# Matching destinations across all four columns of a block from the second message block on, with the match buffers moved from H into BD

A Trainium2 kernel in raw Bass, reviewed for correctness before it was run.

## The reference

~~~python
import numpy as np
import jax
import jax.numpy as jnp
def _softmax(x, axis=-1):
    return jax.nn.softmax(x, axis=axis)
def _gelu(x):
    return jax.nn.gelu(x, approximate=True)
def _silu(x):
    return jax.nn.silu(x)
def _sigmoid(x):
    return jax.nn.sigmoid(x)
def _layernorm(x, axis=-1, eps=1e-05):
    m = jnp.mean(x, axis=axis, keepdims=True)
    v = jnp.var(x, axis=axis, keepdims=True)
    return (x - m) / jnp.sqrt(v + eps)
def _scatter_add(tgt, idx, src, axis=0):
    return tgt.at[idx].add(src)
def _segment_sum(src, seg, n):
    return jax.ops.segment_sum(src, seg, n)
kernel_name = 'mk_gnn_preln_d2_gnn_r32_376f50'
def setup_inputs(seed: int=0):
    np.random.seed(seed)
    _w = jnp.asarray
    def _rec_inputs():
        import jax
        import jax.numpy as jnp
        _gk = jax.random.key(seed)
        x = -0.0002653 + 1 * jax.random.normal(jax.random.fold_in(_gk, 1), (50000, 128), jnp.float32)
        src = jax.random.randint(jax.random.fold_in(_gk, 2), (25000,), 0, 50000, jnp.int32)
        dst = jax.random.randint(jax.random.fold_in(_gk, 3), (25000,), 0, 50000, jnp.int32)
        _o = jnp.argsort(dst, stable=True)
        src = src[_o]
        dst = dst[_o]
        edge_attr_64 = 0.000189758 + 1.00013 * jax.random.normal(jax.random.fold_in(_gk, 12), (25000, 64), jnp.float32)
        return (x, src, dst, edge_attr_64)
    x, src, dst, edge_attr_64 = _rec_inputs()
    def _L0_gnn_setup():
        import jax, jax.numpy as jnp
        import numpy as np
        N, E, D_IN, H, D = (170000, 37500, 128, 4, 32)
        NEG_SLOPE = 0.2
        key = jax.random.key(seed)
        ks = jax.random.split(key, 8)
        x = jax.random.normal(ks[0], (N, D_IN), dtype=jnp.float32)
        W_embed = jax.random.normal(ks[1], (D_IN, H * D), dtype=jnp.float32) * (2.0 / (D_IN + H * D)) ** 0.5
        a_src = jax.random.normal(ks[2], (H, D), dtype=jnp.float32) * (2.0 / (1 + H * D)) ** 0.5
        a_dst = jax.random.normal(ks[3], (H, D), dtype=jnp.float32) * (2.0 / (1 + H * D)) ** 0.5
        W_lin = jax.random.normal(ks[4], (D_IN, H * D), dtype=jnp.float32) * (2.0 / (D_IN + H * D)) ** 0.5
        bias = jnp.zeros((H * D,), dtype=jnp.float32)
        src = jax.random.randint(ks[5], (E,), 0, N, dtype=jnp.int32)
        dst = jax.random.randint(ks[6], (E,), 0, N, dtype=jnp.int32)
        return {'x': x, 'W_embed': W_embed, 'a_src': a_src, 'a_dst': a_dst, 'W_lin': W_lin, 'bias': bias, 'src': src, 'dst': dst}
    _L0_gnn_all = _L0_gnn_setup()
    _L0_gnn_in = {k: v for k, v in _L0_gnn_all.items() if k in ('W_embed', 'a_src', 'a_dst', 'W_lin', 'bias')}
    del _L0_gnn_all
    def _L1_gnn_setup():
        import jax, jax.numpy as jnp
        import numpy as np
        N = 50000
        E = 25000
        D = 128
        BOND = 64
        key = jax.random.key(seed)
        ks = jax.random.split(key, 8)
        h = jax.random.normal(ks[0], (N, D), dtype=jnp.float32)
        edge_index = jax.random.randint(ks[1], (2, E), 0, N, dtype=jnp.int64)
        bond_emb = jax.random.normal(ks[2], (E, BOND), dtype=jnp.float32)
        lim1 = 1.0 / np.sqrt(2 * D + BOND)
        W1 = jax.random.uniform(ks[3], (2 * D + BOND, D), minval=-lim1, maxval=lim1, dtype=jnp.float32)
        b1 = jnp.zeros((D,), dtype=jnp.float32)
        lim2 = 1.0 / np.sqrt(D)
        W2 = jax.random.uniform(ks[4], (D, D), minval=-lim2, maxval=lim2, dtype=jnp.float32)
        b2 = jnp.zeros((D,), dtype=jnp.float32)
        lim3 = 1.0 / np.sqrt(BOND)
        Wa = jax.random.uniform(ks[5], (BOND, 1), minval=-lim3, maxval=lim3, dtype=jnp.float32)
        ba = jnp.zeros((1,), dtype=jnp.float32)
        return {'h': h, 'edge_index': edge_index, 'bond_emb': bond_emb, 'W1': W1, 'b1': b1, 'W2': W2, 'b2': b2, 'Wa': Wa, 'ba': ba}
    _L1_gnn_all = _L1_gnn_setup()
    _L1_gnn_in = {k: v for k, v in _L1_gnn_all.items() if k in ('W1', 'b1', 'W2', 'b2', 'Wa', 'ba')}
    del _L1_gnn_all
    return {'x': x, 'src': src, 'dst': dst, 'edge_attr_64': edge_attr_64, 'L0_gnn_W_embed': _L0_gnn_in['W_embed'], 'L0_gnn_a_src': _L0_gnn_in['a_src'], 'L0_gnn_a_dst': _L0_gnn_in['a_dst'], 'L0_gnn_W_lin': _L0_gnn_in['W_lin'], 'L0_gnn_bias': _L0_gnn_in['bias'], 'L1_gnn_W1': _L1_gnn_in['W1'], 'L1_gnn_b1': _L1_gnn_in['b1'], 'L1_gnn_W2': _L1_gnn_in['W2'], 'L1_gnn_b2': _L1_gnn_in['b2'], 'L1_gnn_Wa': _L1_gnn_in['Wa'], 'L1_gnn_ba': _L1_gnn_in['ba']}
def reference(x, src, dst, edge_attr_64, L0_gnn_W_embed, L0_gnn_a_src, L0_gnn_a_dst, L0_gnn_W_lin, L0_gnn_bias, L1_gnn_W1, L1_gnn_b1, L1_gnn_W2, L1_gnn_b2, L1_gnn_Wa, L1_gnn_ba):
    import jax
    import jax.numpy as jnp
    def _L0_gnn_ref(x, W_embed, a_src, a_dst, W_lin, bias, src, dst):
        import jax, jax.numpy as jnp
        import numpy as np
        N, E, D_IN, H, D = (170000, 37500, 128, 4, 32)
        NEG_SLOPE = 0.2
        n = x.shape[0]
        h = (x @ W_embed).reshape(n, H, D)
        dot_src = jnp.einsum('nhd,hd->nh', h, a_src)
        dot_dst = jnp.einsum('nhd,hd->nh', h, a_dst)
        z = dot_src[src] + dot_dst[dst]
        logit = jnp.where(z >= 0, z, NEG_SLOPE * z)
        m = jax.ops.segment_max(logit, dst, num_segments=n)
        e = jnp.exp(logit - m[dst])
        denom = jax.ops.segment_sum(e, dst, num_segments=n)
        prob = e / denom[dst]
        msg = h[src] * prob[:, :, None]
        out = jax.ops.segment_sum(msg, dst, num_segments=n)
        out = out.reshape(n, H * D)
        out = out + x @ W_lin
        out = out + bias[None, :]
        return out
    def _L1_gnn_ref(h, edge_index, bond_emb, W1, b1, W2, b2, Wa, ba):
        import jax, jax.numpy as jnp
        import numpy as np
        N = 50000
        E = 25000
        D = 128
        BOND = 64
        row, col = (edge_index[0], edge_index[1])
        bond_weights = jax.nn.sigmoid(bond_emb @ Wa + ba)
        messages = jnp.concatenate([h[row], h[col], bond_emb], axis=-1)
        messages = jax.nn.relu(messages @ W1 + b1) @ W2 + b2
        messages = messages * bond_weights
        h_new = jax.ops.segment_sum(messages, row, num_segments=h.shape[0])
        return h + h_new
    edge_index = jnp.stack([src, dst])
    h = jnp.maximum(_layernorm(x, axis=-1), 0.0)
    x = x + _L0_gnn_ref(h, L0_gnn_W_embed, L0_gnn_a_src, L0_gnn_a_dst, L0_gnn_W_lin, L0_gnn_bias, src, dst)
    h = jnp.maximum(_layernorm(x, axis=-1), 0.0)
    x = x + _L1_gnn_ref(h, edge_index, edge_attr_64, L1_gnn_W1, L1_gnn_b1, L1_gnn_W2, L1_gnn_b2, L1_gnn_Wa, L1_gnn_ba)
    return x
_drawn_inputs = setup_inputs
def setup_inputs(seed=0):
    import zlib
    import numpy as np
    out = dict(_drawn_inputs(seed))
    spreads = {'L0_gnn_bias': (0.0, 0.1), 'L1_gnn_b1': (0.0, 0.8), 'L1_gnn_b2': (0.0, 0.297)}
    factors = {'L0_gnn_a_src': 2.843, 'L0_gnn_a_dst': 8.0, 'L1_gnn_Wa': 4.585}
    for name, (base, spread) in spreads.items():
        noise = np.random.default_rng([zlib.crc32(name.encode()), seed]).standard_normal(out[name].shape)
        drawn = base * np.exp(spread * noise) if base else spread * noise
        out[name] = jnp.asarray(drawn.astype(out[name].dtype))
    for name, factor in factors.items():
        out[name] = (out[name] * factor).astype(out[name].dtype)
    return out
~~~

## The kernel before

This version passed the check below.

Parts that the change does not touch are left out, as marked.

~~~python
from contextlib import ExitStack
import concourse.bass as bass
from concourse import mybir
F32 = mybir.dt.float32
BF16 = mybir.dt.bfloat16
I32 = mybir.dt.int32
U8 = mybir.dt.uint8
ALU = mybir.AluOpType
ACT = mybir.ActivationFunctionType
AX_X = mybir.AxisListType.X
P = 128
D = 128
HEADS = 4
HD = D // HEADS
COLS_PER_IT = 4
ROWS = 8
NODES_PER_IT = P * ROWS
SLOPE = 0.2
EPS = 1e-5
BIG = 3.0e38
def gnn_program(nc, x, src, dst, bond, w_embed, a_src, a_dst, w_lin, bias0, w1, b1, w2, b2, wa, ba, out):
    N = x.shape[0]
    E = src.shape[0]
    BOND = bond.shape[1]
    COLS = -(-E // P)
    COLS += -COLS % COLS_PER_IT
    ITS = COLS // COLS_PER_IT
    FULL = E // COLS
    TAIL = E - FULL * COLS
    LAST = FULL
    assert FULL == P - 1 and 0 < TAIL < COLS and ITS % 2 == 1
    assert ITS == -(-N // NODES_PER_IT) and (NODES_PER_IT * ITS - N) % ROWS == 0
    PAD = N + P - 1
    def node0(it):
        return N - NODES_PER_IT if isinstance(it, int) and it == ITS - 1 else NODES_PER_IT * it
    def past(k):
        return not isinstance(k, int) or k > 0
    ROWS_OUT = N + 4 * P
    W = 2 * D
    halves = out.rearrange("n (s d) -> (n s) d", s=2)
    bonds2 = nc.dram_tensor("bond_rows", (2 * P * COLS, BOND), F32, kind="Internal").ap()
    bonds = bonds2[0:P * COLS, :]
    PIECES = 50
    assert E % PIECES == 0 and E // PIECES * BOND % P == 0
    ranked = nc.dram_tensor("ranked_edges", (P * COLS, 2), I32, kind="Internal").ap()
    spill = nc.dram_tensor("base_rows", (P, COLS * D), F32, kind="Internal").ap()
    ctx = ExitStack()
    with ctx:
        def sb(name, shape, dt=F32):
            return ctx.enter_context(nc.sbuf_tensor(name, shape, dt))
        def sem(name):
            return ctx.enter_context(nc.semaphore(name))
        ps = [ctx.enter_context(nc.psum_tensor(f"bank{i}", [P, 512], F32)) for i in range(8)]
        G4 = COLS_PER_IT
        HW = D + HEADS
        H = sb("H", [P, COLS * HW])
        H3 = H[:, :].rearrange("p (j w) -> p j w", w=HW)
        Z = H3[:, :, D:HW]
        BD = sb("BD", [P, COLS * BOND])
        XE = sb("XE", [P, 2, COLS_PER_IT, 2, D])
        XN = sb("XN", [P, 2, ROWS, D])
        R = sb("R", [P, 16, D])
        TS = sb("TS", [P, 2, 512])
        O = sb("O", [P, 2, ROWS, D])
        BS = sb("BS", [P, 2, COLS_PER_IT, D])
# ... lines 66 to 84 left out
        ZD = sb("ZD", [P, COLS, HEADS])
        sx = sb("sx", [P, 4, COLS_PER_IT], I32)
        ident = sb("ident", [P, P])
        ltri = sb("ltri", [P, 2 * P])
        utri = sb("utri", [P, P])
        ones = BD[:, 12032:12032 + P]
# ... lines 91 to 105 left out
        LN = 24
# ... lines 107 to 110 left out
        SPLIT = 112
        CH = 32
        NCH = P // CH
# ... lines 114 to 134 left out
        AHEAD = 3
        STOP = ITS + AHEAD
        XA = [t.rearrange("p (g q d) -> p g q d", g=G4, q=4) for t in (Nf, Of, Rw, Xf)]
# ... lines 138 to 209 left out
        def setup_gpsimd(pool):
            nc.gpsimd.memset(ones, 1.0).then_inc(tri_init, 1)
            pool.wait_ge(tri_init, 1)
            for t, pattern, mult, op in ((ident, [[-1, P]], 1, ALU.is_equal), (ltri[:, P:2 * P], [[-1, P]], 1, ALU.is_gt),
                                         (utri, [[1, P]], -1, ALU.is_gt)):
                nc.gpsimd.affine_select(out=t[:, 0:P], in_=ones, compare_op=op, fill=0.0, base=0,
                                        pattern=pattern, channel_multiplier=mult).then_inc(consts, 1)
            nc.gpsimd.memset(ltri[:, 0:P], 1.0).then_inc(consts, 1)
            nc.gpsimd.iota(spare[:, :], [[2 * P, G4]], base=2 * N + 1, channel_multiplier=2,
                           allow_small_or_imprecise_dtypes=True).then_inc(consts, 1)
# ... lines 220 to 245 left out
        def setup_tensor(pe):
            pe.wait_ge(consts, 4)
            pe.wait_ge(checked, 1)
            nc.tensor.matmul(ps[0][:, 0:1], ltri[:, 0:P], down[:, :], start=True, stop=True).then_inc(summed, 1)
        def setup_vector(dve):
            links = [0]
# ... lines 252 to 291 left out
            with dve.If(dve.value_load(unsorted[0:1, 0:1]) > 0):
# ... lines 293 to 304 left out
                with dve.Fori(0, COLS) as j:
# ... lines 306 to 312 left out
                    for c in range(NCH):
                        keys = H[:, c * CH * COLS:(c + 1) * CH * COLS]
                        before = ltri[:, P + c * CH:P + (c + 1) * CH].rearrange("p (q o) -> p q o", o=1).to_broadcast([P, CH, COLS])
                        chain_j(nc.vector.scalar_tensor_tensor(hit, keys, k, ltri[:, 0:1].to_broadcast([P, CH * COLS]),
                                                               ALU.is_lt, ALU.mult, accum_out=count[:, c, bass.ds(j, 1)]))
                        chain_j(nc.vector.scalar_tensor_tensor(hit3, keys.rearrange("p (q j) -> p q j", j=COLS), k, before,
# ... lines 319 to 361 left out
        def upto(it, last):
            return not isinstance(it, int) or it <= last
        run = ZD[:, :, :]
        s_shift, s_exp = sem("sm_shifted"), sem("sm_exp")
# ... lines 366 to 371 left out
        OT = [BD[:, u * 3072:(u + 1) * 3072].rearrange("p (g w) -> p g w", g=G4) for u in range(4)]
# ... lines 373 to 439 left out
        def rows_vector(dve):
# ... lines 441 to 523 left out
            MOST = COLS - 2 * G4
# ... lines 525 to 534 left out
            PIECE = 4 * G4
# ... lines 536 to 769 left out
        HR, TAILROW = BD[:, 8192:8448], BD[:, 8448:8576]
        DG = [BD[:, 8704 + u * 512:9216 + u * 512].rearrange("p (c q) -> p c q", q=P) for u in range(4)]
        TW, JOIN = BD[:, 10752:10752 + HW], BD[:, 10884:10884 + D]
# ... lines 773 to 779 left out
        work = Xf.rearrange("p (s h q) -> p s h q", s=2, q=256)
        sc_done = [sem(f"sc_done{u}") for u in range(4)]
        st_h = [sem(f"sc_kept{u}") for u in range(4)]
        (sc_x1, sc_var, sc_std, sc_norm, sc_h1, sc_rows, sc_chain, sc_carry, sc_heads, sc_tail, sc_tailrow) = (
# ... lines 784 to 789 left out
        FETCH = 4
# ... lines 791 to 819 left out
        def sums_vector(dve):
            PRE = 3
            STEPS = 10
# ... lines 823 to 825 left out
            def body(it, u, k):
# ... lines 827 to 837 left out
                def step(c):
                    j = it * G4 + c
                    left_of = col(j if isinstance(it, int) and j == 0 else j - 1)
                    mark(nc.vector.scalar_tensor_tensor(H[:, col(j)], H[:, left_of], same[:, bass.ds(j, 1)], H[:, col(j)],
                                                        ALU.mult, ALU.add))
                need(0)
                mark(nc.vector.tensor_tensor(h3, h3, pv, ALU.mult))
                if before:
                    dve.wait_ge(sc_std, it)
                    mark(nc.vector.reciprocal(rstd[:, prev, 0:G4], std[:, prev, 0:G4]))
                else:
                    mark(nc.vector.memset(rstd[:, prev, 0:G4], 0.0))
                need(2)
                step(0)
                if before:
                    mark(nc.vector.tensor_tensor(rstd[:, prev, 0:G4], rstd[:, prev, 0:G4], emask[:, bass.ds(it * G4 - G4, G4)],
                                                 ALU.mult))
                else:
                    mark(nc.vector.memset(nmr[:, prev, 0:G4], 0.0))
                if more:
                    mark(nc.vector.reciprocal(rec[:, par, :, :], run[:, after, :]))
                else:
                    mark(nc.vector.memset(rec[:, par, :, :], 0.0))
                need(5)
                step(1)
                if before:
                    nc.vector.scalar_tensor_tensor(nmr[:, prev, 0:G4], mean_of(prev)[:, 0:G4], -1.0, rstd[:, prev, 0:G4],
                                                   ALU.mult, ALU.mult).then_inc(sc_norm, 1)
                if more:
                    mark(nc.vector.tensor_tensor(rec[:, 2 + par, :, :], rec[:, par, :, :],
                                                 rsrc[:, after].unsqueeze(2).to_broadcast([P, G4, HEADS]), ALU.mult))
                else:
                    mark(nc.vector.memset(rec[:, 2 + par, :, :], 0.0))
                need(7)
                step(2)
                if more:
                    mark(nc.vector.tensor_tensor(Z[:, after, :], Z[:, after, :], rec[:, 2 + par, :, :], ALU.mult))
                else:
                    mark(nc.vector.memset(rec[:, par, :, :], 0.0))
                need(9)
                step(3)
                if past(k):
                    dve.wait_ge(sc_done[u], 16 * G4 * k)
                    dve.wait_ge(st_h[u], 16 * k)
                dve.wait_ge(ld_b[u], 16 * (k + 1))
                if isinstance(it, int) and it < 2:
                    rows_stored(dve, *((1,), (0, 2))[it])
                need(10)
                nc.vector.tensor_tensor(RO4[u][:, :, D:W], hv, BS4[u], ALU.add).then_inc(sc_x1, 1)
                if before:
                    dve.wait_ge(sc_h1, it)
                    last4 = RO4[(u + 3) % 4]
                    nc.vector.tensor_tensor(last4[:, :, D:W], last4[:, :, D:W], last4[:, :, 0:D], ALU.add).then_inc(sc_rows, 1)
                dve.wait_ge(sc_x1, it + 1)
                for pair in range(2):
                    last = nc.vector.bn_stats(st[:, par, pair, :], RO4[u][:, 2 * pair:2 * pair + 2, D:W].rearrange("p c d -> p d c"))
                last.then_inc(sc_var, 1)
                if it == WIDE:
                    nc.vector.tensor_scalar(gsrc, gsrc, 2.0, None, ALU.mult).then_inc(sc_gathers, 1)
                if it == WIDE + 2:
                    first = blk(ROWED[-1]) * G4 + LANE
                    dve.wait_ge(sc_gathers, 1)
                    nc.vector.tensor_scalar(ocol[:, ::-1], gidx[:, first::G4 * SPAN, 0][:, 0:len(ROWED)], float(ROWB), None,
                                            ALU.mult).then_inc(sc_gathers, 1)
                if isinstance(it, int) and it == ITS - 4:
                    join_weights(base + STEPS)
                if isinstance(it, int) and it == ITS - 3:
                    weights()
            def join_weights(at):
                n = [at]
                def link(ins):
                    n[0] += 1
                    ins.then_inc(sc_chain, 1)
                    dve.wait_ge(sc_chain, n[0])
                dve.wait_ge(sc_keys, 1)
                keyr = ps[0][:, 0:2 * P]
                nc.vector.scalar_tensor_tensor(tail_mask, keyr[:, P:2 * P], key0[:, 0:1], ltri[:, P:2 * P], ALU.is_equal, ALU.mult)
                nc.vector.scalar_tensor_tensor(carry_mask, keyr[:, 0:P], key0[:, COLS - 1:COLS], utri[:, :], ALU.is_equal, ALU.mult
                                               ).then_inc(sc_masks, 1)
                nc.vector.tensor_scalar(m_h, keyr, key0[:, 0:1], None, ALU.is_equal)
                link(nc.vector.tensor_scalar(m_t, keyr, key0[:, COLS - 1:COLS], None, ALU.is_equal))
                nc.vector.tensor_scalar(p_h, m_h, -1.0, BIG, ALU.add, ALU.mult)
                link(nc.vector.tensor_scalar(p_t, m_t, -1.0, BIG, ALU.add, ALU.mult))
                dve.wait_ge(sc_ends, 1)
                for s, m in enumerate((p_h, p_t)):
                    for half in range(2):
                        last = nc.vector.tensor_tensor(work[:, s, :, half * P:(half + 1) * P],
                                                       ps[1 + half][:, :].rearrange("p (h q) -> p h q", q=P),
                                                       m[:, half * P:(half + 1) * P].unsqueeze(1).to_broadcast([P, HEADS, P]), ALU.add)
                link(last)
                for s in range(2):
                    last = nc.vector.tensor_reduce(tot[:, s, :], work[:, s, :, :], AX_X, ALU.max)
                link(last)
                nc.vector.tensor_tensor(drop[:, 0, :], edge_max[:, 0, :], tot[:, 0, :], ALU.subtract)
                nc.vector.tensor_tensor(drop[:, 1, :], edge_max[:, 1, :], tot[:, 1, :], ALU.subtract).then_inc(sc_drop, 1)
                extra[0] = n[0] - at
            def weights():
                dve.wait_ge(sc_weights, 1)
                nc.vector.tensor_tensor(w_head, drop[:, 0, :], run[:, 0, :], ALU.mult)
                mark(nc.vector.tensor_tensor(w_tail, drop[:, 1, :], run[:, COLS - 1, :], ALU.mult))
                extra[0] += 1
            rows_stored(dve, 3)
            mark(nc.vector.reciprocal(rec[:, 1, :, :], run[:, 0:G4, :]))
            dve.wait_ge(sc_chain, 1)
            mark(nc.vector.tensor_tensor(rec[:, 3, :, :], rec[:, 1, :, :], rsrc[:, 0:G4].unsqueeze(2).to_broadcast([P, G4, HEADS]),
                                         ALU.mult))
            dve.wait_ge(sc_chain, 2)
            mark(nc.vector.tensor_tensor(Z[:, 0:G4, :], Z[:, 0:G4, :], rec[:, 3, :, :], ALU.mult))
            every4(dve, body)
            n = [PRE + STEPS * ITS + extra[0]]
            def link(ins):
                n[0] += 1
                ins.then_inc(sc_chain, 1)
                dve.wait_ge(sc_chain, n[0])
            heads3 = "p (h d) -> p h d"
            def per_head(v):
                return v.unsqueeze(2).to_broadcast([P, HEADS, HD])
# ... lines 955 to 984 left out
        def sums_tensor(pe):
# ... lines 986 to 997 left out
            def body(it, u, k):
                pe.wait_ge(sc_diag, it + 1)
                pe.wait_ge(sc_x1, it + 1)
                for c in range(G4):
                    first = isinstance(it, int) and it == 0 and c == 0
                    final = isinstance(it, int) and it == ITS - 1 and c == G4 - 1
                    nc.tensor.matmul(ps[6][:, 0:D], DG[u][:, c, :], BS4[u][:, c, :], start=first, stop=final, skip_group_check=True)
                    last = nc.tensor.matmul(ps[5][:, 0:D], DG[u][:, c, :], H[:, col(it * G4 + c)], start=first, stop=final,
# ... lines 1006 to 1012 left out
        def sums_scalar(act):
            def root(par, lo, hi, spread):
                nc.scalar.activation(std[:, par, lo:hi], spread, ACT.Sqrt, bias=epsc[:, 0:1], scale=1.0 / D).then_inc(sc_std, 1)
            def diagonals(it, u):
                act.sem_inc(sc_dgo, 1)
                for c in range(G4):
                    last = nc.scalar.activation(DG[u][:, c, :], ident[:, :], ACT.Copy, scale=hend[:, bass.ds(it * G4 + c, 1)])
                last.then_inc(sc_diag, 1)
            def body(it, u, k):
                par = u % 2
                act.wait_ge(sc_var, it + 1)
                root(par, 0, G4, spread_of(par)[:, 0:G4])
                if upto(it, ITS - 3):
                    if past(k) or u > 1:
                        act.wait_ge(sc_picked, it - 1)
                    diagonals(it + 2, (u + 2) % 4)
                act.wait_ge(sc_norm, it + 1)
                for c in range(G4):
                    last = nc.scalar.activation(RO4[u][:, c, 0:D], RO4[u][:, c, D:W], ACT.Relu, bias=nmr[:, par, c:c + 1],
                                                scale=rstd[:, par, c:c + 1])
                last.then_inc(sc_h1, 1)
                if isinstance(it, int) and it == ITS - 4:
                    act.wait_ge(sc_drop, 1)
                    nc.scalar.activation(drop, drop, ACT.Exp).then_inc(sc_weights, 1)
                    nc.scalar.activation(var[:, 0, 0:1], epsc[:, :], ACT.Sqrt)
            rows_stored(act, 2, 3)
            for n in range(2):
                diagonals(n, n)
            every4(act, body)
            act.wait_ge(sc_var, ITS + 1)
            root(1, 0, 1, var[:, 1, 0:1])
            act.wait_ge(sc_norm, ITS + 1)
            nc.scalar.activation(HR[:, 0:D], HR[:, D:W], ACT.Relu, bias=nmr[:, 1, 0:1], scale=rstd[:, 1, 0:1]).then_inc(sc_h1, 1)
        def sums_gpsimd(pool):
            lim = pool.to_reg(ROWS_OUT - 1)
            rows_stored(pool, 0, 1, 2, 3)
            def body(it, u, k):
                pool.wait_ge(sc_rows, it + 1)
                for c in range(G4):
                    pool.indirect_dma_start(out, bass.IndirectOffsetOnAxis(sidx[:, it * G4 + c:it * G4 + c + 1], 0), RO4[u][:, c, :], None,
                                            bounds_check=lim, oob_is_err=False).then_inc(sc_done[u], 16)
            every4(pool, body)
            pool.wait_ge(sc_rows, ITS + 1)
            pool.indirect_dma_start(out, bass.IndirectOffsetOnAxis(hidx[:, 0:1], 0), HR, None,
                                    bounds_check=lim, oob_is_err=False).then_inc(sc_heads, 16)
            for u in range(4):
                pool.wait_ge(sc_done[u], 16 * G4 * (ITS // 4 + (u == 0)))
            pool.wait_ge(sc_heads, 16)
        XD2 = [BD[:, 7168 + u * 512:7680 + u * 512] for u in range(2)]
        XS4 = [XE[:, u, 2 * v:2 * v + 2, :, :].rearrange("p c s d -> p (c s) d") for u in range(2) for v in range(2)]
        HS, BT, HID, MS = (Nf[:, n * 512:(n + 1) * 512] for n in range(4))
        S2 = [O[:, u, :, :].rearrange("p r d -> p (r d)") for u in range(2)]
        UPD = [BS[:, u, :, :].rearrange("p c d -> p (c d)") for u in range(2)] + [TS[:, u, :] for u in range(2)]
        junk = Rw[:, 0:768]
        cnt, tt, kcol, kdif = (Rw[:, 768 + 4 * n:772 + 4 * n] for n in range(4))
        bprod = Rw[:, 1024:1024 + G4 * BOND]
        HDST = Rw[:, 1280:1280 + G4 * D]
        WIDE = 16
        SPREAD = ITS - 3
        S4 = [H[:, 19200 + n * 2048:21248 + n * 2048] for n in range(2)]
        junk4, upto4 = H[:, 23296:25344], H[:, 25344:25344 + G4 * P]
        ld_s = [sem(f"ms_gathered{u}") for u in range(4)]
        (ms_keys, ms_bond, ms_flip, ms_hs, ms_bt, ms_hid, ms_hidr, ms_msg, ms_scaled, ms_sum, ms_upd, ms_sgo,
         ms_sx, ms_chain, ms_col, ms_zb, ms_bw, ms_fill, ms_hd, ms_flipd, ms_add) = (sem("ms_" + n) for n in (
            "keys", "bond", "flip", "hs", "bt", "hid", "hidr", "msg", "scaled", "sum", "upd", "sgo",
            "sx", "chain", "col", "zb", "bw", "filled", "hd", "flipped_dst", "add"))
        ms_lgo = sem("ms_load_go")
        ROWED = range(7, ITS - 2, 5)
        LANE = G4 - 1
        SPAN = ROWED.step
        LOADED = 32
        ROWB = 4 * D
        srow = BD[0:1, 9216:9216 + len(ROWED) * P].bitcast(I32)
        ocol = BD[:, 12160:12160 + len(ROWED)].bitcast(I32)
        flat = halves.bitcast(U8).rearrange("n c -> (n c)").rearrange("(o c) -> o c", o=1)
        XR2 = [BD[:, n * D:(n + 1) * D] for n in range(2)]
        ld_srow = sem("ms_row_indices")
        ld_r = [sem(f"ms_rows{n}") for n in range(2)]
        def by_rows(it, c):
            return it in ROWED and c == LANE
        def gathered(it):
            return 16 * sum(not by_rows(n, c) for n in range(it % 4, it + 1, 4) for c in range(G4))
        bK, (bB, bS, bH, bM, bU, bD) = ps[0:2], ps[2:8]
        def messages_sync(sp):
            regs = []
            def fetch_rows(it):
                for k, n in enumerate(ROWED):
                    turn = it - (n - 2 - SPAN)
                    if not 0 <= turn < SPAN:
                        continue
                    if k >= 2 and turn == 0:
                        sp.wait_ge(ms_flip, ROWED[k - 2] + 1)
                    for r in range(P * turn // SPAN, P * (turn + 1) // SPAN):
                        if r % LOADED == 0:
                            regs[:] = [sp.alloc_register(f"row{k}_{r + n}") for n in range(LOADED)]
                            sp.load(regs, srow[:, k * P + r:k * P + r + LOADED])
                        at = sp.snap(regs[r % LOADED], donate=True, min_val=0, max_val=2 * (N - 1) * ROWB)
                        sp.dma_start(XR2[k % 2][r:r + 1, :].bitcast(U8), flat[:, bass.ds(at, ROWB)]).then_inc(ld_r[k % 2], 16)
            sp.wait_ge(ld_srow, 16 * len(ROWED))
            for u in range(4):
                sp.wait_ge(sc_done[u], 16 * G4 * (ITS // 4 + (u == 0)))
            sp.wait_ge(sc_heads, 16)
            def body(it, u, k):
                if upto(it, ITS - 5):
                    sp.wait_ge(ms_bond, it + 1)
                    sp.wait_ge(ms_zb, it + 1)
                    sp.sem_inc(ms_lgo, 1)
                    load_bonds(sp, it + 4, u)
                fetch_rows(it)
            every4(sp, body)
        def messages_gpsimd(pool):
            def fetch(it, c):
                u, j = it % 4, blk(it) * G4 + c
                pool.indirect_dma_start(XS4[u][:, c, :], None, halves, bass.IndirectOffsetOnAxis(gidx[:, j, 0:1], 0),
                                        bounds_check=None, oob_is_err=False).then_inc(ld_s[u], 16)
            def body(it, u, k):
                lo, hi = (min(G4 * (it + n) - max(0, it + n - SPREAD), G4 * ITS) for n in (FETCH, FETCH + 1))
                parts = ((0, 1, 2, 3),) if it >= WIDE else ((0, 1), (2, 3))
                pool.wait_ge(ms_sx, it + 1)
                pool.wait_ge(ms_upd, it + 1)
# ... lines 1133 to 1141 left out
                        if by_rows(n // G4, n % G4):
                            continue
                        pool.wait_ge(ms_flip, n // G4 - 3)
                        fetch(n // G4, n % G4)
            pool.wait_ge(sc_gathers, 1)
            for n in range(FETCH):
                for c in range(G4):
                    fetch(n, c)
            every4(pool, body)
            pool.wait_ge(ms_add, 16 * COLS)
        def messages_vector(dve):
            FILLS = 5
            STEPS = FILLS + 3
            def fill(it, u, base):
                n = [0]
                def mark(ins):
                    n[0] += 1
                    ins.then_inc(ms_chain, 1)
                    return base + n[0]
                q = blk(it)
                v = None
                if not isinstance(it, int) or it > 1:
                    dve.wait_ge(ms_flipd, it - 1)
                xd = XD2[u % 2]
                first = isinstance(it, int) and it == 0
                for c in reversed(range(G4)):
                    j = q * G4 + c
                    if v is not None:
                        dve.wait_ge(ms_chain, v)
                    if first and c == G4 - 1:
                        v = mark(nc.vector.tensor_tensor(H[:, col(j)], TAILROW, H[:, col(j)], ALU.add))
                    else:
                        v = mark(nc.vector.scalar_tensor_tensor(H[:, col(j)], H[:, col(j + 1)], nsame[:, bass.ds(j, 1)], H[:, col(j)],
                                                                ALU.mult, ALU.add))
                    if c < G4 - 1:
                        last = nc.vector.scalar_tensor_tensor(xd[:, (c + 1) * D:(c + 2) * D], HR[:, 0:D], hmask[:, bass.ds(j + 1, 1)],
                                                              H[:, col(j + 1)], ALU.mult, ALU.add)
                dve.wait_ge(ms_chain, v)
                nc.vector.scalar_tensor_tensor(xd[:, 0:D], HR[:, 0:D], hmask[:, bass.ds(q * G4, 1)],
                                               H[:, col(q * G4)], ALU.mult, ALU.add).then_inc(ms_fill, 1)
                return v
            def weigh(it, u, k, base):
                dve.wait_ge(ld_c[u], 16 * (k + 1))
                nc.vector.tensor_tensor(bprod.rearrange("p (c b) -> p c b", b=BOND), BC4[u].rearrange("p (c b) -> p c b", b=BOND),
                                        wabr[:, :].unsqueeze(1).to_broadcast([P, G4, BOND]), ALU.mult).then_inc(ms_chain, 1)
                dve.wait_ge(ms_chain, base + FILLS)
                if not isinstance(it, int) or it > 1:
                    dve.wait_ge(ms_bw, it - 1)
                nc.vector.tensor_reduce(zbc[:, u % 2, :], bprod.rearrange("p (c b) -> p c b", b=BOND), AX_X, ALU.add).then_inc(ms_zb, 1)
            def prepare(it, u, k, base):
                fill(it, u, base)
                weigh(it, u, k, base)
            def wide_keys(it, u):
                for c in range(G4):
                    kc = key1[:, bass.ds(blk(it) * G4 + c, 1)]
                    w = (1 + c) * P
                    nc.vector.tensor_scalar(S4[it % 2][:, c * G4 * P:(c + 1) * G4 * P], bK[u % 2][:, :], kc, None, ALU.is_equal)
                    nc.vector.scalar_tensor_tensor(junk4[:, c * G4 * P:c * G4 * P + w], bK[u % 2][:, 0:w], kc, upto4[:, G4 * P - w:],
                                                   ALU.is_equal, ALU.mult, accum_out=cnt[:, c:c + 1])
            def pair_keys(it, u):
                for c in range(G4):
                    kc = key1[:, bass.ds(blk(it) * G4 + c, 1)]
                    p0 = c // 2 * 2 * P
                    nc.vector.tensor_scalar(S2[u % 2][:, c * 2 * P:(c + 1) * 2 * P], bK[u % 2][:, p0:p0 + 2 * P], kc, None, ALU.is_equal)
                    w = (1 + c % 2) * P
                    j0 = c // 2 * 3 * P + c % 2 * P
                    nc.vector.scalar_tensor_tensor(junk[:, j0:j0 + w], bK[u % 2][:, p0:p0 + w], kc, ltri[:, 2 * P - w:2 * P],
                                                   ALU.is_equal, ALU.mult, accum_out=cnt[:, c:c + 1])
            def match(it, u, early, reused, base):
                n = [0]
                def link(ins):
                    n[0] += 1
                    ins.then_inc(ms_chain, 1)
                    dve.wait_ge(ms_chain, base + n[0])
                dve.wait_ge(ms_keys, it + 1)
                if not early:
                    dve.wait_ge(ms_sum, it - 1)
                if isinstance(it, int) and it >= WIDE:
                    wide_keys(it, u)
                else:
                    pair_keys(it, u)
                q = blk(it)
                k4 = key1[:, bass.ds(q * G4, G4)]
                link(nc.vector.tensor_tensor(kdif, spare[:, :], k4, ALU.subtract))
                link(nc.vector.tensor_scalar(tt, cnt, 1.0, None, ALU.min))
                link(nc.vector.tensor_tensor(tt, kdif, tt, ALU.mult))
                if reused:
                    dve.wait_ge(ms_add, 16 * G4 * (it - 3))
                else:
                    dve.wait_ge(sc_done[(u + 1) % 4], 16 * G4 * (ITS // 4 + (u == 3)))
                nc.vector.tensor_tensor(sx[:, (u + 1) % 4, :], tt, k4, ALU.add).then_inc(ms_sx, 1)
            def body(it, u, k):
                late = max(0, it - (ITS - 3)) if isinstance(it, int) else 0
                base = STEPS * it + 3 * FILLS + 3 - FILLS * late
                dve.wait_ge(ms_msg, it + 1)
                dve.wait_ge(ms_bw, it + 1)
                for c in range(G4):
                    last = nc.vector.tensor_scalar(MS[:, c * D:(c + 1) * D], bM[:, c * D:(c + 1) * D], bwc[:, u % 2, c:c + 1],
                                                   None, ALU.mult)
                last.then_inc(ms_scaled, 1)
                if isinstance(it, int) and it == WIDE - 2:
                    nc.vector.tensor_copy(upto4[:, 0:P], ltri[:, 0:P])
                    nc.vector.tensor_copy(upto4[:, P:2 * P], ltri[:, 0:P])
                    nc.vector.tensor_copy(upto4[:, 2 * P:4 * P], ltri[:, :])
                if upto(it, ITS - 2):
                    match(it + 1, (u + 1) % 4, not (past(k) or u), past(k) or u == 3, base)
                if upto(it, ITS - 4):
                    prepare(it + 3, (u + 3) % 4, k + (u >= 1), base + 3)
            dve.wait_ge(sc_tailrow, 1)
            for u in range(4):
                dve.wait_ge(st_h[u], 16 * (ITS // 4 + (u == 0)))
            for n in range(3):
                prepare(n, n, 0, FILLS * n)
            match(0, 0, True, False, 3 * FILLS)
            every4(dve, body)
        def messages_scalar(act):
            def columns(it):
                nc.scalar.copy(kcol, key1[:, bass.ds(blk(it) * G4, G4)]).then_inc(ms_col, 1)
            def weight(it, par):
                act.wait_ge(ms_zb, it + 1)
                nc.scalar.activation(bwc[:, par, :], zbc[:, par, :], ACT.Sigmoid, bias=babr[:, 0:1]).then_inc(ms_bw, 1)
            def take_bond(it):
                act.wait_ge(ms_bond, it + 1)
                if past(it):
                    act.wait_ge(ms_hid, it)
                nc.scalar.copy(BT[0:BOND, :], bB[0:BOND, :]).then_inc(ms_bt, 1)
            def take_src(it):
                act.wait_ge(ms_flip, it + 1)
                if past(it):
                    act.wait_ge(ms_hid, it)
                nc.scalar.copy(HS, bS[:, :]).then_inc(ms_hs, 1)
            def take_dst(it):
                act.wait_ge(ms_flipd, it + 1)
                if past(it):
                    act.wait_ge(ms_hid, it)
                nc.scalar.copy(HDST, bD[:, :]).then_inc(ms_hd, 1)
            def take_hidden(it):
                act.wait_ge(ms_hid, it + 1)
                if past(it):
                    act.wait_ge(ms_msg, it)
                nc.scalar.activation(HID, bH[:, :], ACT.Relu, bias=b1c[:, 0:1]).then_inc(ms_hidr, 1)
            def take_sums(it, u, k):
                act.wait_ge(ms_sum, it + 1)
                if past(k):
                    act.wait_ge(ms_add, 16 * G4 * (it - 3))
                nc.scalar.copy(UPD[u], bU[:, :]).then_inc(ms_upd, 1)
            def body(it, u, k):
                if it == 0:
                    act.wait_ge(ms_sum, 1)
                    nc.scalar.copy(UPD[0], bU[:, :]).then_inc(ms_upd, 1)
                    take_bond(1)
                    take_dst(1)
                    take_src(1)
                    act.wait_ge(ms_keys, 2)
                    columns(2)
                if it == ITS - 2:
                    take_sums(it, u, k)
                if upto(it, ITS - 2):
                    take_hidden(it + 1)
                    if past(it):
                        act.wait_ge(ms_scaled, it)
                    weight(it + 1, (u + 1) % 2)
                if it > 0 and it != ITS - 2:
                    take_sums(it, u, k)
                if upto(it, ITS - 3):
                    take_dst(it + 2)
                    take_src(it + 2)
                    take_bond(it + 2)
                if upto(it, ITS - 4):
                    act.wait_ge(ms_keys, it + 3)
                    columns(it + 3)
            columns(0)
# ... lines 1314 to 1321 left out
        def messages_tensor(pe):
            def keys(it, u, k):
                pe.wait_ge(ms_col, it + 1)
                pe.wait_ge(ld_c[u % 4], 16 * (k + 1))
                if past(it):
                    pe.wait_ge(ms_bt, it)
                if not isinstance(it, int) or it > 1:
                    pe.wait_ge(ms_sx, it - 1)
                for c in range(G4):
                    last = nc.tensor.transpose(bK[u % 2][:, c * D:(c + 1) * D], kcol[:, c:c + 1].to_broadcast([P, P]), ident[:, :])
                last.then_inc(ms_keys, 1)
                for c in range(G4):
# ... lines 1334 to 1373 left out
            def body(it, u, k):
# ... lines 1375 to 1379 left out
                if it == 0:
                    flip_dst(1, 1)
                    flip(1, 1, 0)
                if it == 0 or isinstance(it, int) and it == ITS - 2:
                    hidden_known(it + 1)
                    hidden_src(it + 1)
# ... lines 1386 to 1397 left out
            def sums(it, u, k):
# ... lines 1399 to 1401 left out
                pe.wait_ge(ms_sx, it + 1)
                wide = isinstance(it, int) and it >= WIDE
                for c in range(G4):
                    for b in range(G4) if wide else (c // 2 * 2, c // 2 * 2 + 1):
                        hot = S4[it % 2][:, (G4 * b + c) * P:(G4 * b + c + 1) * P] if wide else \
                            S2[u % 2][:, (2 * b + c % 2) * P:(2 * b + c % 2 + 1) * P]
                        last = nc.tensor.matmul(bU[:, c * D:(c + 1) * D], hot, MS[:, b * D:(b + 1) * D],
# ... lines 1409 to 1449 left out
_INS = ['x', 'src', 'dst', 'edge_attr_64', 'L0_gnn_W_embed', 'L0_gnn_a_src', 'L0_gnn_a_dst', 'L0_gnn_W_lin', 'L0_gnn_bias',
        'L1_gnn_W1', 'L1_gnn_b1', 'L1_gnn_W2', 'L1_gnn_b2', 'L1_gnn_Wa', 'L1_gnn_ba']
def kernel(**inputs):
# ... lines 1453 to 1458 left out
    for name in _INS:
        a = _np.ascontiguousarray(inputs[name])
        arrays[f"in_{name}_dram"] = a
        args.append(nc.dram_tensor(f"in_{name}_dram", a.shape, _mybir.dt.from_np(a.dtype), kind="ExternalInput").ap())
    n = inputs["x"].shape[0]
    args.append(nc.dram_tensor("out_0_dram", (n + 512, 256), _mybir.dt.float32, kind="ExternalOutput").ap())
# ... lines 1465 to 1468 left out
~~~

## The change

The four-column duplicate match (`wide_keys`, sixteen one-hot blocks per step) is to serve every message block except the first, so that the scatter-adds of a block go out as one group instead of two. `WIDE` drops from 16 to 1, and `DOUBLED = 16` keeps the doubling of the gather indices where it was. `H` is not free that early, so the one-hots, the discarded products and the mask `upto4` move to columns 256 to 6144 of `BD`. The mask is built once before the message loop, after the vector engine has waited for the scatters of the previous phase.

~~~diff
--- before.py
+++ after.py
@@ -891,11 +891,11 @@
                 dve.wait_ge(sc_x1, it + 1)
                 for pair in range(2):
                     last = nc.vector.bn_stats(st[:, par, pair, :], RO4[u][:, 2 * pair:2 * pair + 2, D:W].rearrange("p c d -> p d c"))
                 last.then_inc(sc_var, 1)
-                if it == WIDE:
+                if it == DOUBLED:
                     nc.vector.tensor_scalar(gsrc, gsrc, 2.0, None, ALU.mult).then_inc(sc_gathers, 1)
-                if it == WIDE + 2:
+                if it == DOUBLED + 2:
                     first = blk(ROWED[-1]) * G4 + LANE
                     dve.wait_ge(sc_gathers, 1)
                     nc.vector.tensor_scalar(ocol[:, ::-1], gidx[:, first::G4 * SPAN, 0][:, 0:len(ROWED)], float(ROWB), None,
                                             ALU.mult).then_inc(sc_gathers, 1)
@@ -1066,12 +1066,13 @@
         junk = Rw[:, 0:768]
         cnt, tt, kcol, kdif = (Rw[:, 768 + 4 * n:772 + 4 * n] for n in range(4))
         bprod = Rw[:, 1024:1024 + G4 * BOND]
         HDST = Rw[:, 1280:1280 + G4 * D]
-        WIDE = 16
+        WIDE = 1
+        DOUBLED = 16
         SPREAD = ITS - 3
-        S4 = [H[:, 19200 + n * 2048:21248 + n * 2048] for n in range(2)]
-        junk4, upto4 = H[:, 23296:25344], H[:, 25344:25344 + G4 * P]
+        S4 = [BD[:, 2048 + n * 2048:4096 + n * 2048] for n in range(2)]
+        junk4, upto4 = BD[:, 256:256 + 10 * P], BD[:, 1536:1536 + G4 * P]
         ld_s = [sem(f"ms_gathered{u}") for u in range(4)]
         (ms_keys, ms_bond, ms_flip, ms_hs, ms_bt, ms_hid, ms_hidr, ms_msg, ms_scaled, ms_sum, ms_upd, ms_sgo,
          ms_sx, ms_chain, ms_col, ms_zb, ms_bw, ms_fill, ms_hd, ms_flipd, ms_add) = (sem("ms_" + n) for n in (
             "keys", "bond", "flip", "hs", "bt", "hid", "hidr", "msg", "scaled", "sum", "upd", "sgo",
@@ -1195,9 +1196,9 @@
                 for c in range(G4):
                     kc = key1[:, bass.ds(blk(it) * G4 + c, 1)]
                     w = (1 + c) * P
                     nc.vector.tensor_scalar(S4[it % 2][:, c * G4 * P:(c + 1) * G4 * P], bK[u % 2][:, :], kc, None, ALU.is_equal)
-                    nc.vector.scalar_tensor_tensor(junk4[:, c * G4 * P:c * G4 * P + w], bK[u % 2][:, 0:w], kc, upto4[:, G4 * P - w:],
+                    nc.vector.scalar_tensor_tensor(junk4[:, c * w // 2:c * w // 2 + w], bK[u % 2][:, 0:w], kc, upto4[:, G4 * P - w:],
                                                    ALU.is_equal, ALU.mult, accum_out=cnt[:, c:c + 1])
             def pair_keys(it, u):
                 for c in range(G4):
                     kc = key1[:, bass.ds(blk(it) * G4 + c, 1)]
@@ -1215,9 +1216,9 @@
                     dve.wait_ge(ms_chain, base + n[0])
                 dve.wait_ge(ms_keys, it + 1)
                 if not early:
                     dve.wait_ge(ms_sum, it - 1)
-                if isinstance(it, int) and it >= WIDE:
+                if it >= WIDE:
                     wide_keys(it, u)
                 else:
                     pair_keys(it, u)
                 q = blk(it)
@@ -1238,12 +1239,8 @@
                 for c in range(G4):
                     last = nc.vector.tensor_scalar(MS[:, c * D:(c + 1) * D], bM[:, c * D:(c + 1) * D], bwc[:, u % 2, c:c + 1],
                                                    None, ALU.mult)
                 last.then_inc(ms_scaled, 1)
-                if isinstance(it, int) and it == WIDE - 2:
-                    nc.vector.tensor_copy(upto4[:, 0:P], ltri[:, 0:P])
-                    nc.vector.tensor_copy(upto4[:, P:2 * P], ltri[:, 0:P])
-                    nc.vector.tensor_copy(upto4[:, 2 * P:4 * P], ltri[:, :])
                 if upto(it, ITS - 2):
                     match(it + 1, (u + 1) % 4, not (past(k) or u), past(k) or u == 3, base)
                 if upto(it, ITS - 4):
                     prepare(it + 3, (u + 3) % 4, k + (u >= 1), base + 3)
@@ -1252,8 +1249,13 @@
                 dve.wait_ge(st_h[u], 16 * (ITS // 4 + (u == 0)))
             for n in range(3):
                 prepare(n, n, 0, FILLS * n)
             match(0, 0, True, False, 3 * FILLS)
+            for u in range(4):
+                dve.wait_ge(sc_done[u], 16 * G4 * (ITS // 4 + (u == 0)))
+            nc.vector.tensor_copy(upto4[:, 0:P], ltri[:, 0:P])
+            nc.vector.tensor_copy(upto4[:, P:2 * P], ltri[:, 0:P])
+            nc.vector.tensor_copy(upto4[:, 2 * P:4 * P], ltri[:, :])
             every4(dve, body)
         def messages_scalar(act):
             def columns(it):
                 nc.scalar.copy(kcol, key1[:, bass.ds(blk(it) * G4, G4)]).then_inc(ms_col, 1)
~~~

## The check

The check is the build for the chip, then a run in the instruction-level simulator with its race detector on. The run must end, and the outputs must be finite and agree with the reference within bounds. The ways it can end:

A. it passes
B. a data race: two accesses to the same memory (SBUF, PSUM or DRAM) that nothing orders, a PSUM bank conflict among them
C. a semaphore race: a wait that different increments can meet, or an increment or clear that is not ordered with a wait and can change what the wait sees
D. deadlock or hang: instructions wait on each other for ever, whether the build finds the cycle, the simulator stops, or the run times out
E. NaN or inf turns up in an output or on the way
F. wrong values: finite, but they differ from the reference by more than the check allows
G. a read of memory that was never written or still holds another tile's data, or an access out of bounds
H. the build refuses the kernel: no space, an operand or instruction that the hardware rules do not allow, or a check of the builder such as low-precision accumulation
I. the chip stops the program with an error

## The review, before the run

**Sizes.** `COLS` is 196, `ITS` is 49 and `BD` has 12544 columns. `junk4` takes 256:1536, `upto4` 1536:2048, `S4[0]` 2048:4096 and `S4[1]` 4096:6144. `XR2` ends at 256. `XD2` starts at 7168, `HR` at 8192, and `srow` and `ocol` lie higher. There is no overlap among these names. The definitions of `RO4`, `BS4` and `BC4` are not shown. Four `RO4` buffers (4096), four `BS4` (2048) and four `BC4` (1024) would fill 0:7168 exactly, which fits the chosen limit of 6144.

**Packing of `junk4`.** `c * w // 2` gives 0, 128, 384 and 768 for widths 128, 256, 384 and 512. The pieces are disjoint and end at 1280 = 10·P.

**Earlier users of that memory.**
- The scatters that read `RO4` are covered by the new `dve.wait_ge(sc_done[u], 16 * G4 * (ITS // 4 + (u == 0)))`. That is 13 trips for u = 0 and 12 for the others, the full totals.
- The `st_h` waits come before `prepare`.
- The tensor engine's reads of `BS4` precede its key transposes, and `match(0)` waits for `ms_keys`.
- The new waits cannot block: the scatters need `sc_rows`, which the vector engine has already raised, and the `rows_stored` waits, which the vector engine has itself passed.

**`S4` reuse.** `dve.wait_ge(ms_sum, it - 1)` protects the buffer used two blocks earlier. Block 1 skips it as `early`, but that is the first use of `S4[1]`. The tensor engine reads after `ms_sx` reaches `it + 1`.

**Consistency of the mode.** `match`, `sums` and the `parts` of `messages_gpsimd` all switch at block 1. The loop index must be an integer, since `fetch_rows` and `parts` compare it directly, so dropping `isinstance` looks harmless. `match` still makes three `ms_chain` increments, so the bases hold. `gsrc` is doubled at 16 and `ocol` formed at 18, as before.

**Least trusted place: the mask `upto4`.** Three `tensor_copy` instructions write it after `match(0)`. None increments a semaphore. `body(0)` then waits for `ms_msg` 1 and `ms_bw` 1, issues four scalings of `MS`, and `match(1)` waits for `ms_keys` 2. The second instruction of `wide_keys(1, 1)` reads `upto4[:, G4 * P - w:]`.

The first vector increment after the copies is `ms_scaled`, and the vector engine never waits on it. `ms_msg` 1 and `ms_bw` 1 cannot depend on the copies. The first `link`, on `kdif`, comes after `wide_keys`.

The old code copied in `body(WIDE - 2)`, so all of `match(WIDE - 1)`, with its three waits, lay between write and read. The new place corresponds to `body(WIDE - 1)`, with no such wait.

The Trainium skill, page "VectorE: DVE Perf Modes", says program order on this engine does not make a read after a write safe. It also says one intervening instruction removed the measured staleness, so silicon may well be right here. The kernel holds the detector to the stricter rule: `kdif` is linked so that `cnt` is complete before the next instruction reads it, and `sc_x1` is waited for before `bn_stats`.

One thing could still order the pair. If the tensor engine issued `keys(1)` after `sums(0)`, and `sums(0)` waits for `ms_scaled` 1, then `ms_keys` 2 would imply that the copies had finished. The visible waits of `keys(1)` (`ms_col`, `ld_c`, `ms_bt`) contain nothing of the kind. The visible `if it == 0:` block holds `flip_dst(1, 1)` and `flip(1, 1, 0)` but not `keys(1, ...)`. That suggests the keys come earlier, though the lines are hidden.

**Numerics.** The mask and the sixteen products keep the already working wide layout. In-order simulation would give right values, so a failure should be an ordering report.

Chances: A 0.34, B 0.53, C 0.02, D 0.02, E 0.01, F 0.04, G 0.02, H 0.02, I 0.00

Forecast: B

## The result

The version failed with a data race.

~~~text
RaceCondition: Single-core race (core 0)
READ(BD) without proper synchronization with prior op WRITE(BD) which is DVE instruction #2468, but this READ is only synchronized with DVE instructions through #2464.
Prior Instruction I-19974 : DVE TensorCopy out=[dt.float32@BD_set+1792:[[12544, 128], [1, 256]]] in=[dt.float32@ltri_set:[[256, 128], [1, 256]]] 
Current Instruction I-19983 : DVE TensorScalarPtr out=[dt.float32@BD_set+256:[[12544, 128], [1, 128]], dt.float32@R_set+768:[[2048, 128], [1, 1]]] in=[dt.float32@bank1_set:[[512, 128], [1, 128]], dt.float32@key1_set+188:[[196, 128], [1, 1]], dt.float32@BD_set+1920:[[12544, 128], [1, 128]]] op0=AluOpType.is_equal reverse0=False op1=AluOpType.mult reverse1=False apply_transpose=False is_tensor_scalar_addr=False is_scalar_tensor_tensor=True is_tensor_tensor_scan=False negate_second_output=False 
~~~

## The repair

A later version passed the same check. Against the failing version:

~~~diff
--- before.py
+++ after.py
@@ -1243,24 +1243,24 @@
                 if upto(it, ITS - 2):
                     match(it + 1, (u + 1) % 4, not (past(k) or u), past(k) or u == 3, base)
                 if upto(it, ITS - 4):
                     prepare(it + 3, (u + 3) % 4, k + (u >= 1), base + 3)
             dve.wait_ge(sc_tailrow, 1)
             for u in range(4):
                 dve.wait_ge(st_h[u], 16 * (ITS // 4 + (u == 0)))
             for n in range(3):
                 prepare(n, n, 0, FILLS * n)
-            match(0, 0, True, False, 3 * FILLS)
             for u in range(4):
                 dve.wait_ge(sc_done[u], 16 * G4 * (ITS // 4 + (u == 0)))
             nc.vector.tensor_copy(upto4[:, 0:P], ltri[:, 0:P])
             nc.vector.tensor_copy(upto4[:, P:2 * P], ltri[:, 0:P])
             nc.vector.tensor_copy(upto4[:, 2 * P:4 * P], ltri[:, :])
+            match(0, 0, True, False, 3 * FILLS)
             every4(dve, body)
         def messages_scalar(act):
             def columns(it):
                 nc.scalar.copy(kcol, key1[:, bass.ds(blk(it) * G4, G4)]).then_inc(ms_col, 1)
             def weight(it, par):
                 act.wait_ge(ms_zb, it + 1)
                 nc.scalar.activation(bwc[:, par, :], zbc[:, par, :], ACT.Sigmoid, bias=babr[:, 0:1]).then_inc(ms_bw, 1)
             def take_bond(it):
                 act.wait_ge(ms_bond, it + 1)
~~~

## Which parts matter

Each of these was run through the same check:

- only the part of the repair at lines 1252 to 1252 (from `match(0, 0, True, False, 3 * FILLS)`) of the failing version: failed with a data race, as before
- only the part of the repair at lines 1258 to 1258 (from `every4(dve, body)`) of the failing version: failed with a data race ("RaceCondition: Single-core race (core 0) / READ(R) without proper synchronization with prior op WRITE(R) which is DVE instruction #2470, but this READ is only synchronized with DVE instructions through #2464. / Prior Instruction I-19977 : DVE TensorScalarPtr out=[dt.float32@R_set:[[2048, 128], [1, 128]], dt.float32@R_set+768:[[2048, 128], [1, 1]]] in=[dt.float32@bank0_set:[[512, 128], [1, 128]], dt.float32@key1_set+192:[[196, 128], [1, 1]], dt.float32@ltri_set+128:[[256, 128], [1, 128]]] op0=AluOpType.is_equal reverse0=False op1=AluOpType.mult reverse1=F")

## Why

**The lines.** The version writes the mask here, after `match(0, 0, True, False, 3 * FILLS)` and directly before `every4(dve, body)`:

`nc.vector.tensor_copy(upto4[:, 2 * P:4 * P], ltri[:, :])`

This copy and the two before it carry no `then_inc`. `wide_keys` reads the mask as `upto4[:, G4 * P - w:]`. With `WIDE = 1` the first such read is in `match(1)`, which `body(0)` calls.

**The addresses.** `upto4` starts at `BD` column 1536. The third copy therefore writes 1792:2048, the printed `BD_set+1792` with 256 columns. For c = 0, w is 128 and the read is 1920:2048, the printed `BD_set+1920`. Its output `BD_set+256` is the start of `junk4`, and `bank1_set` is `bK[1]`, the keys of an odd block. Its key column is 188, and the second part-run below shows 192 for block 0.

**The numbers.** `match(0)` ends with three linked instructions and then the unlinked add into `sx`, which increments `ms_sx`. If the third link is #2464, the add is #2465 and the copies are #2466 to #2468. That fits the message: the write is #2468 and the read is synchronized through #2464, the last instruction whose `ms_chain` increment the vector engine had waited for.

After the copies the engine waits for `ms_msg` 1, `ms_bw` 1 and `ms_keys` 2, and issues four scalings of `MS` and one `S4` comparison. The message shows that none of those waits carries it past #2464. The first `link` in `match(1)` comes only after all of `wide_keys`.

The tool stopped at the first pair. By the widths, c = 1 also reads the third copy, c = 2 reaches the second and c = 3 reaches all three. They are equally unordered.

**The repair.** It moves `match(0, ...)` below the copies. Its first `link` then waits for `ms_chain` 16: three `prepare` calls give 15, and `kdif` adds one. That increment comes from a vector instruction issued after the copies. Two more links follow, all before `body(0)`. This orders the mask before its reader, so it is a cure and not a silenced check. It restores what the earlier version had, where `match(WIDE - 1)` lay between copies and first wide read.

**The parts.**
- Removing the early call alone failed with a data race, as before: nothing with a link then stands between copies and read.
- Adding the late call alone also failed. `match(0)` then runs twice with the same base. The first run has already raised `ms_chain` to 18, so the second run's waits for 16 to 18 are met at once and order nothing. The write #2470 is its first `scalar_tensor_tensor`, into `cnt` at `R_set+768`. The reader is cut off in the print; the read of `cnt` that forms `tt` fits.

Both halves are needed.

**Not the cause.** The values of `WIDE` and `DOUBLED`, the packing of `junk4`, the dropped `isinstance`, the buffer positions in `BD` and the `sc_done` loop all stand unchanged in the version that passed. Whether that loop is needed was not run separately.

## On a chip

Probably only the checker objects, though nothing shown guarantees it. The Trainium skill's "VectorE: DVE Perf Modes" reports stale data for a vector instruction that directly follows its producer without a semaphore, and says one intervening vector instruction removed it; by the code, five stand between the last copy and the first read of the mask. No run on a chip is shown.

## The review in hindsight

The forecast was right, and the fault named is the one the tool reported. The deciding step was to list the increments after the copies: "None increments a semaphore", and "The first `link`, on `kdif`, comes after `wide_keys`." Comparing with the old place, where "all of `match(WIDE - 1)`, with its three waits, lay between write and read", pointed at the very move that repaired it.

The review left one path open: `ms_keys` 2 might have implied `ms_scaled` 1 through lines that are left out. The message closes it, since the read is synchronized only through #2464. The review's checks of sizes, of the packing of `junk4` and of the other waits are not contradicted, since those lines remain in the version that passed; the sizes it guessed for `RO4`, `BS4` and `BC4` are still not shown.

## What to carry to other kernels

When set-up code moves next to its first use, look for the wait that used to lie between them, including waits that belonged to unrelated work. On the vector engine program order alone does not count as ordering for the race detector: check for an explicit drain, or for a wait that can be met only after an increment from the writer or from a later compute instruction of that engine. In a second call of a linked helper with the same base the links give no further order, because the first call has already met their waits.
